# A change to a kernel

A Trainium2 kernel in raw Bass. Each change is traced through the code before it is run; then its result is given, and at the end why.

## The inputs

From the reference program:

~~~python
kernel_name = 'mk_decoder_preln_d4_seqx_r8_0bc415'
~~~

The reference program's inputs, by name, type and shape:

~~~text
x: float32 [8, 56, 128]
ctx_1024: float32 [8, 1500, 128]
mask_BxS2_ik0: int32 [8, 1500]
L0_attn_in_proj_w: float32 [384, 128]
L0_attn_in_proj_b: float32 [384]
L0_attn_out_w: float32 [128, 128]
L0_attn_out_b: float32 [128]
L0_attn_lin1_w: float32 [512, 128]
L0_attn_lin1_b: float32 [512]
L0_attn_lin2_w: float32 [128, 512]
L0_attn_lin2_b: float32 [128]
L0_attn_ln1_g: float32 [128]
L0_attn_ln1_b: float32 [128]
L0_attn_ln2_g: float32 [128]
L0_attn_ln2_b: float32 [128]
L0_xattn_Wq: float32 [128, 128]
L0_xattn_Wkv: float32 [256, 128]
L0_xattn_Wout: float32 [128, 128]
L0_ffn_ln_g: float32 [128]
L0_ffn_ln_b: float32 [128]
L0_ffn_Wq: float32 [128, 1024]
L0_ffn_Wk: float32 [128, 1024]
L0_ffn_Wv: float32 [128, 1024]
L0_ffn_q_scale: float32 [16, 1, 64]
L0_ffn_k_scale: float32 [16, 1, 64]
L0_ffn_Wo: float32 [1024, 128]
L0_ffn_gate_w: float32 [128, 8]
L0_ffn_gate_b: float32 [8]
L0_ffn_w1: float32 [8, 128, 512]
L0_ffn_b1: float32 [8, 512]
L0_ffn_w2: float32 [8, 512, 128]
L0_ffn_b2: float32 [8, 128]
L1_attn_norm1_w: float32 [128]
L1_attn_Wq: float32 [128, 128]
L1_attn_Wk: float32 [128, 128]
L1_attn_Wv: float32 [128, 128]
L1_attn_beta_w: float32 [128, 1]
L1_attn_beta_b: float32 [1]
L1_attn_Wo: float32 [128, 128]
L1_attn_alpha_logit: float32 [128]
L1_attn_norm2_w: float32 [128]
L1_attn_w_gate: float32 [128, 256]
L1_attn_w_up: float32 [128, 256]
L1_attn_w_down: float32 [256, 128]
L1_ffn_Wg: float32 [128, 8]
L1_ffn_W1: float32 [8, 128, 512]
L1_ffn_b1: float32 [8, 512]
L1_ffn_W2: float32 [8, 512, 128]
L1_ffn_b2: float32 [8, 128]
L2_attn_w_norm: float32 [128]
L2_attn_W_in: float32 [512, 128]
L2_attn_W_dt: float32 [256, 256]
L2_attn_b_dt: float32 [256]
L2_attn_W_out: float32 [128, 256]
L2_xattn_q_w: float32 [128, 128]
L2_xattn_q_b: float32 [128]
L2_xattn_k_w: float32 [128, 128]
L2_xattn_k_b: float32 [128]
L2_xattn_v_w: float32 [128, 128]
L2_xattn_v_b: float32 [128]
L2_ffn_weight: float32 [128, 128]
L3_attn_time_decay: float32 [64]
L3_attn_time_first: float32 [64]
L3_attn_W_key: float32 [64, 128]
L3_attn_W_value: float32 [64, 128]
L3_attn_W_output: float32 [128, 64]
L3_attn_W_shift: float32 [128, 128]
L3_attn_shift_gate: float32 [128]
L3_attn_ln_w: float32 [128]
L3_attn_ln_b: float32 [128]
L3_xattn_Wq: float32 [128, 128]
L3_xattn_bq: float32 [128]
L3_xattn_Wk: float32 [128, 128]
L3_xattn_bk: float32 [128]
L3_xattn_Wv: float32 [128, 128]
L3_xattn_bv: float32 [128]
L3_xattn_Wo: float32 [128, 128]
L3_xattn_bo: float32 [128]
L3_ffn_router: float32 [128, 8]
L3_ffn_experts_gate: float32 [8, 128, 64]
L3_ffn_experts_up: float32 [8, 128, 64]
L3_ffn_experts_down: float32 [8, 64, 128]
L3_ffn_shared_gate: float32 [128, 128]
L3_ffn_shared_up: float32 [128, 128]
L3_ffn_shared_down: float32 [128, 128]
~~~

## The kernel

This version passes the check below. Parts that the changes do not touch are left out, as marked.

~~~python
import concourse.bass as bass
from concourse import mybir
from contextlib import ExitStack
import math
import numpy as np
B, S, D = 8, 56, 128
T = B * S
SK = 1500
KP, KJ = 125, 12
E, F = 8, 512
# ... lines 11 to 16 stand in the diff
    ("ident", 128), ("mean", 128), ("ones", 128), ("half", 128),
    ("fold", S), ("blk8", 16), ("blk16", 32), ("headmask", 16), ("causal", S),
    ("iota", 8), ("reset", T), ("inlow", TT), ("inup", TT), ("offlow", TT), ("upper", TT),
    ("hadamard", 128),
    ("l0a_q", 128), ("l0a_k", 128), ("l0a_v", 128), ("l0a_out", 128), ("l0a_w1", F), ("l0a_w2", F),
    ("l0x_q", 128), ("l0x_qr", 128), ("l0x_k", 128), ("l0x_kr", 128), ("l0x_v", 128), ("l0x_out", 128),
    ("l0f_gate", 8), ("l0f_b1", E * FC),
# ... lines 24 to 52 left out
NBIG = sum(n for _, n in BIG0)
XL = [
    dict(name="l0x", hd=16, G=4, R=32, K1=128, K2=128, halves=1, rope=True, scale=0.25, valid=0),
    dict(name="l2x", hd=8, G=8, R=16, K1=65, K2=97, halves=2, rope=False, scale=1 / math.sqrt(8), valid=1),
    dict(name="l3x", hd=8, G=8, R=16, K1=65, K2=97, halves=2, rope=False, scale=8 ** -0.5, valid=2),
]
MASKROW, SHIFTROW = 64, 96
def slots(cfg):
    two = cfg["halves"] == 2
    out = []
    for s in range(KJ):
        scores = [2 * s, 2 * s + 1] if two else [s]
        if two:
            maxima = [3 * (s - 1) + k for k in range(3)] if 1 <= s <= 8 else []
        else:
            maxima = [2 * (s - 3) + k for k in range(2)] if 3 <= s <= 8 else []
        other = []
        if s < 3:
            other = [("V", s)] + ([("F", 0)] if s == 0 else [])
        elif cfg["rope"] and s < 6:
            other = [("T", s - 3)]
        elif cfg["rope"] and s < 9:
            other = [("K", s - 6), ("R", s - 6)]
        elif cfg["rope"] and s == 9:
            other = [("G", 0)]
        elif s < 6:
            other = [("K", s - 3)]
        if s == 9:
            other = other + [("DG", 0)]
# ... lines 82 to 87 stand in the diff
    def at(self, L, b, k=0):
        return b * self.per[L] + (B * sum(self.per[:L]) + k)
UNITS = Count(KJ, 2 * KJ, 2 * KJ)
MAXES = Count(12, 24, 24)
ONE, THREE, SHIFTS = Count(1, 1, 1), Count(3, 3, 3), Count(1, 2, 2)
LAG = 3
KUSES = Count(6, 3, 3)
# ... lines 95 to 97 left out
NORM_AT = {name: n + 1 for n, (name, _) in enumerate(NORMS)}
MEAN_AT = {name: sum(c for _, c in NORMS[:n + 1]) for n, (name, _) in enumerate(NORMS)}
def build(nc, small, big0, big1, ctx, mrow, mcol, rope, out, scratch):
    f32, f16, bf16 = mybir.dt.float32, mybir.dt.float16, mybir.dt.bfloat16
    i32, u32 = mybir.dt.int32, mybir.dt.uint32
    ALU, ACT, AX = mybir.AluOpType, mybir.ActivationFunctionType, mybir.AxisListType
    kscr, qscr, mscr, cscr = scratch
    es = ExitStack()
    with es:
# ... lines 107 to 109 left out
        def sem(name):
            if name not in made:
                made[name] = es.enter_context(nc.semaphore(name))
            return made[name]
        W = sb("W", [128, NSMALL])
        WB = sb("WB", [128, NBIG])
        def w(name, a=0, n=None, p=128, p0=0):
            o, m = LATE_AT[name] if name in LATE_AT else AT[name]
            return (WB if name in LATE_AT else W)[p0:p, o + a:o + a + (m - a if n is None else n)]
# ... lines 119 to 124 left out
        X = w("x")
        IDN = w("ident")
        Y = sb("Y", [128, T])
        Z = sb("Z", [128, T])
        XC = sb("XC", [128, T])
        SQ = sb("SQ", [128, T])
        RS = sb("RS", [128, T])
        KS = sb("KS", [128, 2, 12000 + 288], f16)
        KS32 = KS[:, :, :].rearrange("p a n -> p (a n)").bitcast(f32)
        R = sb("R", [128, 2 * KJ * D + 2 * SK + SK])
        CT = R[0:KP, 0:2 * KJ * D].rearrange("p (a j d) -> p a j d", a=2, j=KJ)
        KHL = R[:, 2 * KJ * D:2 * KJ * D + 2 * SK].bitcast(f16).rearrange(
            "p (a h n) -> p a h n", a=2, h=2)
        CTT = R[:, 2 * KJ * D + 2 * SK:]
        VA = sb("VA", [KP, 2, KJ * 264], f16)
        QS = sb("QS", [128, 2, 1024], f16)
        QH = sb("QH", [128, 2, T], f16)
        PH = sb("PH", [KP, 4, 8, SP2], f16)
        PL = sb("PL", [KP, 4, 8, SP2], f16)
        PR = (XC, SQ)
        MX = sb("MX", [128, 2, 24])
        MM = sb("MM", [128, 2, 8])
        DG = sb("DG", [128, 1024], f16)
        RD = sb("RD", [128, 2, 8])
        OM = sb("OM", [128, 2, 2, 128])
        VC = sb("VC", [KP, 2, KJ])
        VALID = sb("VALID", [KP, 3, B, KJ])
        AO = sb("AO", [128, 1 + B, S])
        GC = sb("GC", [128, B, 128])
        SEL96 = sb("SEL96", [128, 128], f16)
        ONE16 = sb("ONE16", [128, KP], f16)
        IDH = sb("IDH", [128, 128], f16)
        PS = es.enter_context(nc.psum_tensor("PS", [128, 8, 512], f32))
# ... lines 158 to 160 left out
        def link(eng, name, ins):
            chains[name] = chains.get(name, 0) + 1
            ins.then_inc(sem(name), 1)
            eng.wait_ge(sem(name), chains[name])
        def one(i):
            return bass.ds(i, 1)
# ... lines 167 to 169 left out
        V, A, G, PE = nc.vector, nc.scalar, nc.gpsimd, nc.tensor
        def mm(out_, l, r, start=True, stop=True, skip=False):
            return PE.matmul(out_, l, r, start=start, stop=stop, skip_group_check=skip)
        CLEAR = 1
        def norm_pe(pe, name, src, ready):
            if dict(NORMS)[name]:
                pe.wait_ge(*ready)
                mm(bank(0), w("mean"), src).then_inc(sem("mean_ready"), 1)
            pe.wait_ge(sem("square_ready"), NORM_AT[name])
            mm(bank(1), w("mean"), SQ[:, :]).then_inc(sem("var_ready"), 1)
        def norm_act(act, name, src, eps, ready=None):
            if dict(NORMS)[name]:
                act.wait_ge(sem("centred"), MEAN_AT[name])
                src = XC[:, :]
            else:
                act.wait_ge(*ready)
            A.activation(SQ[:, :], src, ACT.Square).then_inc(sem("square_ready"), 1)
            act.wait_ge(sem("var_ready"), NORM_AT[name])
            link(act, "act_chain", A.activation(RS[:, :], bank(1), ACT.Ln, bias=eps))
            A.activation(RS[:, :], RS[:, :], ACT.Exp, scale=-0.5).then_inc(sem("rstd_ready"), 1)
        def norm_dve(dve, name, src, dst, gain=None, shift=None):
            if dict(NORMS)[name]:
                dve.wait_ge(sem("mean_ready"), MEAN_AT[name])
                V.tensor_tensor(XC[:, :], src, bank(0), ALU.subtract).then_inc(sem("centred"), 1)
                src = XC[:, :]
            dve.wait_ge(sem("rstd_ready"), NORM_AT[name])
            if gain is None:
                V.tensor_tensor(dst, src, RS[:, :], ALU.mult).then_inc(sem("norm_ready"), 1)
            elif shift is None:
                V.scalar_tensor_tensor(dst, src, gain, RS[:, :], ALU.mult, ALU.mult).then_inc(sem("norm_ready"), 1)
# ... lines 200 to 202 left out
        def normed(eng, name):
            eng.wait_ge(sem("norm_ready"), NORM_AT[name])
        def x_is(n):
            return sem("x_ready"), n + 1
# ... lines 207 to 214 left out
        def l0a_pe(pe):
# ... lines 216 to 224 left out
            def scores(b):
# ... lines 226 to 256 left out
        def l0a_act(act):
            norm_act(act, "l0a", X, 1e-5)
            act.wait_ge(sem("l0a_proj"), 2)
            A.activation(k0, bank(3), ACT.Identity, bias=w("l0a_bk")).then_inc(sem("l0a_kv"), 1)
            act.wait_ge(sem("l0a_proj"), 3)
            A.activation(v0.rearrange("p (a n) -> p a n", a=2), PS[0:S, 4:6, :], ACT.Copy).then_inc(sem("l0a_kv"), 1)
            for b in range(B):
                act.wait_ge(sem("l0a_less"), b + 1)
                A.activation(SM[0:S, b % 2, :], SM[0:S, b % 2, :], ACT.Exp).then_inc(sem("l0a_exp"), 1)
            act.wait_ge(sem("l0a_pv"), B)
            for n in range(2):
                A.activation(OG[:, n * 512:(n + 1) * 512], PS[0:S, 2 + n, :], ACT.Gelu).then_inc(sem("l0a_gelu"), 1)
            norm_act(act, "l0a_1", None, 1e-5)
            for f in range(FC):
                act.wait_ge(sem("l0a_up"), f + 1)
                A.activation(H4[:, f, :], bank((2, 3, 6, 7)[f]), ACT.Gelu, bias=w("l0a_b1", f, 1)).then_inc(sem("l0a_h"), 1)
# ... lines 273 to 281 left out
        def l0a_dve(dve):
# ... lines 283 to 285 left out
            def less(b):
# ... lines 287 to 291 left out
                V.tensor_tensor(SM[0:S, b % 2, :].rearrange("p (a h t) -> p a h t", a=2, h=8), ps,
                                bc(M16.rearrange("p (a h) -> p a h", a=2).unsqueeze(3), S, 2, 8, S),
                                ALU.subtract).then_inc(sem("l0a_less"), 1)
            less(0)
            for b in range(B):
# ... lines 297 to 301 left out
                link(dve, "dve_chain", V.tensor_reduce(
                    D16, SM[0:S, b % 2, :].rearrange("p (h t) -> p h t", h=16), AX.X, ALU.add))
# ... lines 304 to 318 left out
        ROPE_K = KS[:, 0, 6144:6144 + 6000].bitcast(f32)
        ROPE_Q = sb("ROPE_Q", [128, 2, S])
        SR = sb("SR", [128, 2, 512], f16)
        KT = KS[:, 1, 6144:6144 + 6000].bitcast(f32).rearrange("p (c r n) -> p c r n", c=3, r=2)
# ... lines 323 to 327 left out
        def folds(L, n):
            return L * (B + 1) + n
        CTX = R[:, 0:2 * SK].rearrange("p (a k) -> p a k", a=2)
        def features(L, u):
            return CTX[:, u, :] if L else CTT
        K_HALF = [(4, 5, 5), (0, 5, 5)]
        Q_DMAS, C_DMAS = (8, 8, 8), (1, 1, 1)
        def va(cfg, u):
            return VA[:, u, 0:KJ * cfg["G"] * (4 * cfg["hd"] + 1)].rearrange(
                "p (j g n) -> p j g n", j=KJ, g=cfg["G"])
        def ks(cfg, u, k=128):
            return KS[0:k, u, 0:cfg["G"] * SK].rearrange("p (g n) -> p g n", g=cfg["G"])
        def qs(cfg, u):
            return QS[:, u, 0:cfg["G"] * 128].rearrange("p (g h t) -> p g h t", g=cfg["G"], h=2)
        def steps(eng, L, step):
            step(-1, 0, -2, False, False, True)
            step(-1, 1, -1, False, True, True)
            with eng.Fori(0, 3) as i:
                for u in range(2):
# ... lines 347 to 352 stand in the diff
            sp.wait_ge(sem("q_split"), L + 1)
            sp.dma_start(qscr, QH[:, :, :]).then_inc(sem("q_out"), 16)
            sp.wait_ge(sem("q_out"), 16 * (L + 1))
            def stack_k(i, u, b, half):
                gs = cfg["G"] // cfg["halves"]
                g0 = half * gs
                done = sem(f"k_in{u}{half}")
                for n in range(4):
                    sp.dma_start(ks(cfg, u)[cfg["R"] * n:cfg["R"] * (n + 1), g0:g0 + gs, :],
                                 kscr[u, :, n % 2, :].rearrange("(g p) n -> p g n", p=cfg["R"])[:, g0:g0 + gs, :]
                                 ).then_inc(done, 16)
                if cfg["valid"]:
                    sp.dma_start(ks(cfg, u)[MASKROW:MASKROW + 1, g0:g0 + gs, :],
                                 bc(mscr[cfg["valid"] - 1, one(b), :].unsqueeze(1), 1, gs, SK)).then_inc(done, 16)
            def step(i, u, b, has_d, has_c, has_b):
                if has_b:
                    ic, uc = later(i, u, 2)
                    if L == 0:
                        if has_d:
                            sp.wait_ge(sem("t_ready"), THREE.at(L, b + 1))
                            sp.wait_ge(sem("g_ready"), ONE.at(L, b + 1))
                        sp.dma_start(CT[:, uc, :, :], ctx[one(b + 2)].rearrange("o (p j) d -> (o p) j d", j=KJ)
                                     ).then_inc(sem(f"ctx_in{uc}"), 16)
                    else:
                        if has_d:
                            sp.wait_ge(sem("v_ready"), THREE.at(L, b + 1))
                        sp.dma_start(CTX[:, uc, :], cscr[one(b + 2)].rearrange("o d k -> (o d) k")
                                     ).then_inc(sem(f"ctx_in{uc}"), 16)
                if has_c:
                    ic, uc = later(i, u, 1)
                    if has_d:
                        sp.wait_ge(sem("s_ready"), UNITS.at(L, b, CLEAR))
# ... lines 385 to 389 left out
                    for h in range(2):
                        for n in range(4):
                            r0 = cfg["R"] * n + cfg["hd"] * h
                            src = qscr[:, n // 2, bass.ds((b + 1) * S, S)].rearrange(
                                "(g h p) t -> h p g t", h=2, p=cfg["hd"])[h]
                            sp.dma_start(qs(cfg, uc)[r0:r0 + cfg["hd"], :, h, 0:S], src
                                         ).then_inc(sem(f"q_in{uc}"), 16)
                if has_b:
                    ic, uc = later(i, u, 2)
                    if L == 0:
                        sp.wait_ge(sem("t_copied"), THREE.at(L, b + 3))
                        sp.dma_start(cscr[one(b + 2)].rearrange("o d k -> (o d) k"), CTT).then_inc(sem("ctt_out"), 16)
                    if cfg["rope"]:
                        sp.wait_ge(sem("k_split"), THREE.at(L, b + 3))
                    else:
                        sp.wait_ge(sem("k_free"), KUSES.at(L, b + 3))
                    if has_d:
                        for half in range(cfg["halves"]):
                            sp.wait_ge(sem(f"k_in{u}{half}"), dma_at(L, i, K_HALF[half]))
                    sp.dma_start(kscr[uc], KHL[:, uc, :, :]).then_inc(sem(f"k_out{uc}"), 16)
                    if cfg["halves"] == 2:
                        sp.wait_ge(sem(f"k_out{uc}"), dma_at(L, ic, C_DMAS))
                        if has_d:
                            sp.wait_ge(sem("s_ready"), UNITS.at(L, b, KJ + CLEAR))
                        stack_k(ic, uc, b + 2, 0)
            for b in range(-2, B - 1):
                step(b // 2, b % 2, b, b >= 0, b >= -1, b < B - 2)
            if L == 0:
# ... lines 418 to 424 stand in the diff
            mm(bank(2), w(nm + "_q"), Y[:, :]).then_inc(sem("q_proj"), 1)
            if cfg["rope"]:
                mm(bank(3), w(nm + "_qr"), Y[:, :]).then_inc(sem("q_proj"), 1)
            pe.wait_ge(sem("q_split"), L + 1)
            if L == 0:
                pe.wait_ge(sem("sel_ready"), 1)
# ... lines 431 to 482 stand in the diff
                    for k in range(4):
                        g = half * 4 + k
                        dst = PS[0:KP, 3 + m % 3, k * 112:(k + 1) * 112].rearrange("p (h t) -> p h t", h=2)
                        last = mm(dst, ks(cfg, u, cfg["K2"])[:, g, j * KP:(j + 1) * KP],
                                  qs(cfg, u)[0:cfg["K2"], g, :, 0:S], True, not cfg["rope"])
                        if cfg["rope"]:
# ... lines 489 to 491 left out
                def pv_unit(m):
                    half, j = divmod(m, KJ)
                    pe.wait_ge(sem("l_ready"), UNITS.at(L, b, m + 1 + 2))
                    for k in range(4):
                        g = half * 4 + k
                        mm(PS[:, 6, g * wide:(g + 1) * wide], PH[:, m % 4, 2 * k:2 * k + 2, :],
                           va(cfg, u)[:, j, g, :], j == 0 and g == 0, False, True)
                        last = mm(PS[:, 6, g * wide:g * wide + 2 * hd + 1], PL[:, m % 4, 2 * k:2 * k + 2, :],
                                  va(cfg, u)[:, j, g, 0:2 * hd + 1], False, j == KJ - 1, True)
                    last.then_inc(sem("p_ready"), 1)
                def max_unit(c):
                    g, third = divmod(c, 3)
                    if c == 0:
                        pe.wait_ge(sem(f"q_in{u1}"), dma_at(L, i1, Q_DMAS))
# ... lines 506 to 513 stand in the diff
                    pe.wait_ge(sem("sh_copied"), SHIFTS.at(L, b + 1))
                units = 12 * cfg["halves"]
                for scores, maxima, other in slots(cfg):
                    if has_d:
                        for m in scores:
                            score_unit(m)
                            if m >= LAG:
                                pv_unit(m - LAG)
                    if has_c:
                        for c in maxima:
# ... lines 524 to 542 stand in the diff
                i1, u1 = later(i, u, 1)
                i2, u2 = later(i, u, 2)
                for scores, maxima, other in slots(cfg):
                    if has_d:
                        for m in scores:
                            act.wait_ge(sem("s_ready"), UNITS.at(L, b, m + 1 + CLEAR))
                            act.wait_ge(sem("p_ready"), UNITS.at(L, b, m - 3 + 4))
                            A.activation(PH[:, m % 4, :, 0:S],
                                         PS[0:KP, 3 + m % 3, 0:T].rearrange("p (h t) -> p h t", h=8), ACT.Exp)
                            act.wait_ge(sem("l_ready"), UNITS.at(L, b, m - 1 + 2))
                            A.activation(PR[m % 2][0:KP, :], PS[0:KP, 3 + m % 3, 0:T], ACT.Exp
                                         ).then_inc(sem("e_ready"), 1)
                    for kind, c in other:
                        if kind == "T" and has_b:
                            act.wait_ge(sem("t_ready"), THREE.at(L, b + 2, c + 1))
# ... lines 558 to 582 stand in the diff
                def by_token(k):
                    return bc(ROPE_Q[:, k, :].unsqueeze(1), 128, B, S)
                dve.wait_ge(sem("rope_in"), 48)
                dve.wait_ge(sem("q_proj"), 1)
                link(dve, "dve_chain", V.tensor_tensor(Z[:, :].rearrange("p (b t) -> p b t", b=B),
                     bank(2).rearrange("p (b t) -> p b t", b=B), by_token(0), ALU.mult))
                dve.wait_ge(sem("q_proj"), 2)
# ... lines 590 to 592 left out
                link(dve, "dve_chain", V.tensor_scalar(Z[:, :], Z[:, :], cfg["scale"], None, ALU.mult))
            else:
                dve.wait_ge(sem("q_proj"), L + 2)
                link(dve, "dve_chain", V.tensor_scalar(Z[:, :], bank(2), w(nm + "_bq"), cfg["scale"], ALU.add, ALU.mult))
            link(dve, "dve_chain", V.tensor_copy(QH[:, 0, :], Z[:, :]))
            V.tensor_tensor(QH[:, 1, :], Z[:, :], QH[:, 0, :], ALU.subtract).then_inc(sem("q_split"), 1)
            def step(i, u, b, has_d, has_c, has_b):
# ... lines 600 to 614 stand in the diff
                            dst = va(cfg, u1)
                            if c == 0:
                                V.tensor_copy(VC[:, u1:u1 + 1, :], VALID[:, cfg["valid"], one(b + 1), :]
                                              ).then_inc(sem("valid_here"), 1)
# ... lines 619 to 625 stand in the diff
                            dve.wait_ge(sem("v_high"), THREE.at(L, b + 1, c + 1))
                            V.tensor_tensor(dst[:, 4 * c:4 * c + 4, :, 2 * hd + 1:wide], v, high, ALU.subtract
# ... lines 628 to 636 stand in the diff
                                    dve.wait_ge(sem("k_split"), THREE.at(L, b + 1, c + 1))
                                dve.wait_ge(sem("k_ready"), KUSES.at(L, b + 2, 2 * c + r + 1))
                                V.tensor_tensor(KT[:, c, r, :], src, ROPE_K[:, r * SK + c * 500:r * SK + (c + 1) * 500],
                                                ALU.mult).then_inc(sem("k_free"), 1)
                            else:
                                dve.wait_ge(sem("kh_ready"), THREE.at(L - 1, b + 2, c + 1))
                                V.scalar_tensor_tensor(KHL[:, u2, 1, c * 500:(c + 1) * 500], src, w(nm + "_bk"),
# ... lines 644 to 650 stand in the diff
                            V.tensor_tensor(DG[:, 0:G_ * 128].rearrange("p (g n) -> p g n", g=G_),
                                            bc(IDH[:, :].unsqueeze(1), 128, G_, 128),
                                            bc(MM[:, u1, 0:G_].unsqueeze(2), 128, G_, 128), ALU.mult
                                            ).then_inc(sem("dg_ready"), 1)
                if has_d:
                    pv = PS[:, 6, 0:G_ * wide].rearrange("p (g n) -> p g n", g=G_)
                    om = OM[:, u, :, :].rearrange("p a (g n) -> p a g n", g=G_)
                    dve.wait_ge(sem("p_ready"), UNITS.at(L, b + 1, 4))
                    V.reciprocal(RD[:, u, 0:G_], pv[:, :, 2 * hd])
                    V.tensor_copy(om[:, 0], pv[:, :, 0:2 * hd]).then_inc(sem("om_half"), 1)
                    dve.wait_ge(sem("om_half"), OM_STEPS.at(L, b, 1))
                    V.tensor_tensor(om[:, 1], bc(w("blk8" if hd == 8 else "blk16").unsqueeze(1), 128, G_, 2 * hd),
                                    bc(RD[:, u, 0:G_].unsqueeze(2), 128, G_, 2 * hd), ALU.mult)
                    V.tensor_tensor(om[:, 0], om[:, 0], pv[:, :, 2 * hd + 1:wide], ALU.add).then_inc(sem("om_half"), 1)
                    dve.wait_ge(sem("om_half"), OM_STEPS.at(L, b, 2))
# ... lines 666 to 690 stand in the diff
                                pool.wait_ge(sem(f"k_out{u2}"), dma_at(L, i, C_DMAS))
                            G.tensor_tensor(hi, KT[:, c, 0, :], KT[:, c, 1, :], ALU.add).then_inc(sem("k_high"), 1)
                            pool.wait_ge(sem("k_high"), THREE.at(L, b + 2, c + 1))
                            G.tensor_tensor(KT[:, c, 0, :], KT[:, c, 0, :], KT[:, c, 1, :], ALU.add
                                            ).then_inc(sem("k_whole"), 1)
                            pool.wait_ge(sem("k_whole"), THREE.at(L, b + 2, c + 1))
                            G.tensor_tensor(lo, KT[:, c, 0, :], hi, ALU.subtract).then_inc(sem("k_split"), 1)
            steps(pool, L, step)
        def l0x_end_pe(pe):
            pe.wait_ge(sem("f_copied"), folds(0, B + 1))
            mm(bank(2), w("l0x_out"), AO[:, 1:, :]).then_inc(sem("l0x_o"), 1)
# ... lines 702 to 705 left out
        GB = KS32[:, 0:E * T].rearrange("p (e t) -> p e t", e=E)
        HR = KS32[:, 4096:4096 + 3 * T].rearrange("p (a t) -> p a t", a=3)
# ... lines 708 to 712 left out
        def moe_pe(pe, nm, hin):
            pe.wait_ge(sem("router_cf"), ROUTER_AT[nm])
            for e in range(E):
                if e >= 2:
                    pe.wait_ge(sem("moe_gb"), MOE_AT[nm] * E + e - 1)
                mm(bank(2 + e % 2), bc(w("ident", e, 1, 8), 8, 128), CF[:, :]).then_inc(sem("moe_bc"), 1)
            def down(m):
                pe.wait_ge(sem("moe_hg"), MOE_AT[nm] * E * FC + m + 1)
                mm(bank(6), wb("w2", m * 128, 128), HR[:, m % 3, :], m == 0, False).then_inc(sem("moe_dn"), 1)
            pe.wait_ge(sem("moe_gb"), MOE_AT[nm] * E + E)
            for m in range(E * FC):
                if m >= 4:
                    pe.wait_ge(sem("moe_hid"), MOE_AT[nm] * E * FC + m - 3)
# ... lines 726 to 730 left out
            mm(bank(6), w(nm + "_b2", 0, 128, 8), CF[:, :], False, True).then_inc(sem("moe_sum"), 1)
        def moe_act(act, nm, func):
            for m in range(E * FC):
                act.wait_ge(sem("moe_up"), MOE_AT[nm] * E * FC + m + 1)
                if m >= 3:
                    act.wait_ge(sem("moe_dn"), MOE_AT[nm] * E * FC + m - 2)
                A.activation(HR[:, m % 3, :], bank(2 + m % 4), func, bias=w(nm + "_b1", m, 1)
                             ).then_inc(sem("moe_hid"), 1)
        def moe_dve(dve, nm):
            for e in range(E):
                dve.wait_ge(sem("moe_bc"), MOE_AT[nm] * E + e + 1)
                V.tensor_copy(GB[:, e, :], bank(2 + e % 2)).then_inc(sem("moe_gb"), 1)
            dve.wait_ge(sem("moe_gb"), MOE_AT[nm] * E + E)
            for m in range(E * FC):
                dve.wait_ge(sem("moe_hid"), MOE_AT[nm] * E * FC + m + 1)
                V.tensor_tensor(HR[:, m % 3, :], HR[:, m % 3, :], GB[:, m // FC, :], ALU.mult
                                ).then_inc(sem("moe_hg"), 1)
        def router_pe(pe, nm, hin, weights, bias=None):
# ... lines 749 to 754 left out
        def to_experts_pe(pe, nm, mats):
            pe.wait_ge(sem("router_route"), ROUTER_AT[nm])
# ... lines 757 to 762 left out
        def softmax_dve(dve, nm, top=False):
            dve.wait_ge(sem("router_logits"), ROUTER_AT[nm])
            link(dve, "dve_chain", V.tensor_copy(TK[:, 0], PS[0:TT, 7, 0:32].rearrange("p (j e) -> p j e", j=NT)))
            link(dve, "dve_chain", V.tensor_reduce(TS[:, 0, :], TK[:, 0], AX.X, ALU.max))
            V.tensor_tensor(TK[:, 1], TK[:, 0], col(0), ALU.subtract).then_inc(sem("router_gless"), 1)
# ... lines 768 to 776 left out
            dve.wait_ge(sem("router_gexp"), ROUTER_AT[nm])
            link(dve, "dve_chain", V.tensor_reduce(TS[:, 1, :], TK[:, 1], AX.X, ALU.add))
            link(dve, "dve_chain", V.reciprocal(TS[:, 1, :], TS[:, 1, :]))
        def softmax_act(act, nm):
            act.wait_ge(sem("router_gless"), ROUTER_AT[nm])
            A.activation(TK[:, 1], TK[:, 1], ACT.Exp).then_inc(sem("router_gexp"), 1)
# ... lines 783 to 789 left out
        def l0f_pe(pe):
# ... lines 791 to 810 left out
            def scores(b):
# ... lines 812 to 854 left out
        def l0f_act(act):
            norm_act(act, "l0f", X, 1e-5)
            norm_act(act, "l0f_1", None, 1e-5)
            def inverse(m):
# ... lines 859 to 862 left out
                A.activation(RR[:, m % 2, :], RR[:, m % 2, :], ACT.Exp, scale=-0.5).then_inc(sem("l0f_rs"), 1)
            for m in range(16):
# ... lines 865 to 867 left out
                A.activation(RQ[:, m % 2, :], bank(2 + m % 2), ACT.Square).then_inc(sem("l0f_sq"), 1)
# ... lines 869 to 871 left out
            for b in range(B):
# ... lines 873 to 878 left out
                A.activation(SB2[:, b % 2, :], SB2[:, b % 2, :], ACT.Exp).then_inc(sem("l0f_e"), 1)
# ... lines 880 to 886 left out
        def l0f_pool(pool):
            pool.wait_ge(*x_is(2))
            G.memset(QK[:, 0:8, :, S:SP2], 0.0).then_inc(sem("l0f_clear"), 1)
        def l0f_dve(dve):
# ... lines 891 to 899 left out
            def less(b):
# ... lines 901 to 908 left out
                V.tensor_tensor(s, s, bc(m8.unsqueeze(2), 128, 8, S), ALU.subtract).then_inc(sem("l0f_sb"), 1)
# ... lines 910 to 990 left out
        def l1a_act(act):
# ... lines 992 to 994 left out
            A.activation(SQ[:, :], bank(2), ACT.Square).then_inc(sem("l1a_ksq"), 1)
            act.wait_ge(sem("l1a_proj"), 2)
            A.activation(AL[:, 0:1], w("l1a_alpha"), ACT.Sigmoid).then_inc(sem("l1a_gates"), 1)
            A.activation(lbt, bank(3), ACT.Sigmoid, bias=w("l1a_bb")).then_inc(sem("l1a_gates"), 1)
            act.wait_ge(sem("l1a_kss"), 1)
            A.activation(lnr, bank(6), ACT.Sqrt).then_inc(sem("l1a_norm"), 1)
            norm_act(act, "l1a_2", Z[:, :], 1e-6, (sem("l1a_sb"), 13))
            for n in range(2):
                act.wait_ge(sem("l1a_mlp"), 2 * n + 2)
                A.activation(piece(n), bank(2 + n), ACT.Silu).then_inc(sem("l1a_silu"), 1)
        def l1a_dve(dve):
# ... lines 1006 to 1023 left out
            def done(k):
# ... lines 1025 to 1080 left out
        def l1x_act(act):
            norm_act(act, "l1x", X, 1e-5)
            act.wait_ge(sem("l1x_less"), 1)
            A.activation(LX, LX, ACT.Exp, scale=1 / math.sqrt(D)).then_inc(sem("l1x_e"), 1)
        def l1x_dve(dve):
# ... lines 1086 to 1089 left out
            V.tensor_tensor(LX.rearrange("p (a b n) -> p a b n", a=2, b=4), LXP,
                            bc(m8.rearrange("p (a b) -> p a b", a=2).unsqueeze(3), S, 2, 4, 128),
                            ALU.subtract).then_inc(sem("l1x_less"), 1)
# ... lines 1093 to 1154 left out
        def l2a_act(act):
            norm_act(act, "l2a", X, 1e-5)
            norm_act(act, "l2a_1", Y[:, :], 1e-5, (sem("norm_ready"), NORM_AT["l2a"]))
            for n in range(4):
                act.wait_ge(sem("l2a_uz"), n + 1)
                A.activation(r(n), bank(2 + n), ACT.Silu).then_inc(sem("l2a_silu"), 1)
            for n in range(2):
                act.wait_ge(sem("l2a_dt"), n + 1)
                A.activation(r(4 + n), bank(6 + n), ACT.Sigmoid, bias=w("l2a_bdt", n, 1)).then_inc(sem("l2a_lam"), 1)
# ... lines 1164 to 1176 left out
        def l2x_end_dve(dve):
            dve.wait_ge(sem("f_copied"), folds(1, B + 1))
# ... lines 1179 to 1183 left out
        def l2f_pe(pe):
# ... lines 1185 to 1190 left out
            PE.transpose(PS[:, 3, 0:128], R[:, 512:640], IDN).then_inc(sem("l2f_t"), 1)
# ... lines 1192 to 1239 left out
        def l3a_act(act):
            A.activation(GD[:, 0:1], w("l3a_gate"), ACT.Sigmoid).then_inc(sem("l3a_vecs"), 1)
            A.activation(GD[0:ST, 2:3], w("l3a_first", p=ST), ACT.Exp).then_inc(sem("l3a_vecs"), 1)
            A.activation(GD[0:ST, 3:4], w("l3a_decay", p=ST), ACT.Exp).then_inc(sem("l3a_vecs"), 1)
# ... lines 1244 to 1246 left out
            A.activation(R[0:ST, 0:T], bank(3, T, ST), ACT.Sigmoid).then_inc(sem("l3a_sig"), 1)
            act.wait_ge(sem("l3a_sig"), 1)
            act.wait_ge(sem("l3a_neg"), 1)
            A.activation(R[0:ST, 0:T], R[0:ST, 0:T], ACT.Exp, scale=VEC[0:ST, 0:1]).then_inc(sem("l3a_sig"), 1)
# ... lines 1251 to 1273 left out
        def l3x_end_dve(dve):
            dve.wait_ge(sem("f_copied"), folds(2, B + 1))
# ... lines 1276 to 1305 left out
        def l3f_act(act):
            norm_act(act, "l3f", X, 1e-5)
            softmax_act(act, "l3f")
            for n in range(5):
# ... lines 1310 to 1312 left out
                A.activation(r(2 * (n % 2)), bank(2 if n % 2 else 5), ACT.Silu).then_inc(sem("l3f_silu"), 1)
# ... lines 1314 to 1335 left out
        KT32 = VA[:, 0, 0:2 * B * KJ].bitcast(i32)
        R16 = R[0:8, SK:2 * SK].bitcast(f16).rearrange("p (v k) -> p v k", v=2)
        @block.sync
        def _(sp):
# ... lines 1340 to 1342 left out
            sp.dma_start(R[0:8, 0:SK].bitcast(i32), mrow).then_inc(sem("mask_in"), 16)
            sp.dma_start(KT32, mcol).then_inc(sem("mask_in"), 16)
            for n in range(2):
                sp.dma_start(ROPE_K[:, n * SK:(n + 1) * SK], rope[:, n * SK:(n + 1) * SK]).then_inc(sem("rope_in"), 16)
            sp.dma_start(ROPE_Q[:, :, :], rope[:, 2 * SK:2 * SK + 2 * S].rearrange("p (a t) -> p a t", a=2)
# ... lines 1348 to 1357 left out
            if LAYERS > 5:
                sp.wait_ge(*x_is(3))
# ... lines 1360 to 1366 left out
            sp.wait_ge(*x_is(LAYERS))
# ... lines 1368 to 1370 left out
        def _(pool):
            for ap, value in ((SEL96[:, :], 0.0), (ONE16[:, :], 1.0), (QS[:, :, :], 0.0), (PH[:, :, :, :], 1.0),
                              (PL[:, :, :, :], 0.0), (OM[:, 1, :, :], 0.0)):
                link(pool, "pool_chain", G.memset(ap, value))
            G.memset(SEL96[:, 96:97], 1.0).then_inc(sem("sel_ready"), 1)
            pool.wait_ge(sem("sel_ready"), 1)
            pool.sem_inc(sem("pool_ready"), 1)
            pool.sem_inc(sem("om_ready"), 1)
            pool.sem_inc(sem("qs_clear"), 1)
            pool_layers = [l0a_pool, lambda e: x_pool(e, 0), l0f_pool, None, None, None, None,
                           lambda e: x_pool(e, 1), None, None, lambda e: x_pool(e, 2), None]
            for layer in pool_layers[:LAYERS]:
                if layer:
# ... lines 1384 to 1390 stand in the diff
            V.tensor_copy(IDH[:, :], IDN)
            dve.wait_ge(sem("mask_in"), 32)
            V.tensor_scalar(R16[:, 0, :], R[0:8, 0:SK].bitcast(i32), 0.0, -BIG, ALU.is_gt, ALU.mult
                            ).then_inc(sem("mask_rows"), 1)
            V.tensor_scalar(R16[:, 1, :], R[0:8, 0:SK].bitcast(i32), 0.0, -BIG, ALU.is_equal, ALU.mult
                            ).then_inc(sem("mask_rows"), 1)
            cols = KT32.rearrange("p (b j) -> p b j", b=B)
# ... lines 1398 to 1407 left out
        def _(act):
            act.sem_inc(sem("e_ready"), 3)
            A.preload_act_table_set("natural_log_exp_and_others")
            act.wait_ge(*x_is(0))
# ... lines 1412 to 1415 left out
        def _(pe):
            pe.sem_inc(sem("s_ready"), CLEAR)
            pe.sem_inc(sem("p_ready"), 4)
# ... lines 1419 to 1423 left out
def constants():
    c = {}
    eye = np.eye(128, dtype=np.float32)
    c["ident"] = eye
    c["mean"] = np.full((128, 128), 1 / 128, np.float32)
    c["ones"] = np.ones((128, 128), np.float32)
    c["half"] = np.kron(np.eye(2), np.ones((64, 64))).astype(np.float32)
    row = np.arange(128)
    c["fold"] = (row[:, None] % SP2 == np.arange(S)[None]).astype(np.float32)
    c["blk8"] = (row[:, None] // SP2 == np.arange(16)[None] // 8).astype(np.float32)
    c["blk16"] = (row[:, None] // SP2 == np.arange(32)[None] // 16).astype(np.float32)
    c["headmask"] = (row[:, None] // 8 == np.arange(16)[None]).astype(np.float32)
    q = row[:, None] % SP2
    c["causal"] = np.where((np.arange(S)[None] > q) & (q < S), -1e9, 0).astype(np.float32)
    c["iota"] = np.tile(np.arange(8, dtype=np.float32), (128, 1))
    c["reset"] = np.tile((np.arange(T) % S != 0).astype(np.float32), (128, 1))
    t, s = row[:, None], np.arange(TT)[None]
    same, near = t // S == s // S, t // 7 == s // 7
    c["inlow"] = -((t > s) & near).astype(np.float32)
    c["inup"] = -((t < s) & near).astype(np.float32)
# ... lines 1444 to 1450 left out
def rope_tables():
# ... lines 1452 to 1458 left out
    order = (np.arange(KP)[None, :] * KJ + np.arange(KJ)[:, None]).reshape(-1)
    parts = [cos[:, order], sin[:, order], cos[:, :S], sin[:, :S]]
    return np.ascontiguousarray(np.concatenate([np.tile(a, (8, 1)) for a in parts], 1), dtype=np.float32)
# ... lines 1462 to 1539 left out
~~~

## The check

Each version is built for the chip and then run in the instruction-level simulator with its race detector on. The run must end, and the outputs must be finite and agree with the reference within bounds. A version can fail by a data race, a semaphore race, a deadlock, NaN or inf, wrong values, a read of memory that it has not written, or a refusal by the build. The simulator fills memory that was never written with NaN and refuses most reads of bytes that still belong to an earlier tile.

## Change 1, to the kernel above

~~~diff
--- before.py
+++ after.py
@@ -11,6 +11,7 @@
 FC = F // 128
 TT, NT = 112, 4
 SP2 = 64
+ONE_ONE = float(np.array([1, 1], np.float16).view(np.float32)[0])
 BIG = 60000.0
 SMALL = [
     ("x", T),
@@ -82,6 +83,9 @@
         out.append((scores, maxima, other))
     out.append(([], [], [("SH", c) for c in range(cfg["G"] // 4)]))
     return out
+def short_banks(cfg):
+    order = [use for _, _, other in slots(cfg) for use in other if use[0] != "DG"]
+    return {use: (7, 2)[n % 2] for n, use in enumerate(order)}
 class Count:
     def __init__(self, *per):
         self.per = per
@@ -347,6 +351,10 @@
                     step(i, u, i * 2 + u, True, True, True)
             step(3, 0, 6, True, True, False)
             step(3, 1, 7, True, False, False)
+        def low_unit(eng, unit, L, b, m):
+            eng.wait_ge(sem("e_ready"), UNITS.at(L, b, m + 1 + 3))
+            unit.tensor_tensor(PL[:, m % 4, :, 0:S], PR[m % 2][0:KP, :].rearrange("p (h t) -> p h t", h=8),
+                               PH[:, m % 4, :, 0:S], ALU.subtract).then_inc(sem("l_ready"), 1)
         def x_sp(sp, L):
             cfg = XL[L]
             sp.wait_ge(sem("qs_clear"), L + 1)
@@ -418,7 +426,7 @@
                 sp.wait_ge(sem("ctt_out"), 16 * B)
         def x_pe(pe, L):
             cfg = XL[L]
-            nm, hd = cfg["name"], cfg["hd"]
+            nm, hd, banks = cfg["name"], cfg["hd"], short_banks(cfg)
             wide = 4 * hd + 1
             norm_pe(pe, nm, X, x_is((1, 7, 10)[L]))
             normed(pe, nm)
@@ -431,52 +439,55 @@
             def step(i, u, b, has_d, has_c, has_b):
                 i1, u1 = later(i, u, 1)
                 i2, u2 = later(i, u, 2)
-                before = []
+                before = {7: [], 2: []}
                 if has_d:
-                    before = [(sem("sh_copied"), SHIFTS.at(L, b + 1))]
+                    before[7] = [(sem("sh_copied"), SHIFTS.at(L, b + 1))]
+                    before[2] = [(sem("g_copied"), ONE.at(L, b + 2))] if cfg["rope"] and has_c else before[7][:]
                 elif has_c:
-                    before = [(sem("g_copied"), ONE.at(L, 1)) if cfg["rope"] else (sem("k_free"), KUSES.at(L, 1))]
-                def use7(kind, c):
-                    for k in before:
+                    before[7] = [(sem("k_free"), KUSES.at(L, 1))]
+                    before[2] = [(sem("g_copied"), ONE.at(L, 1)) if cfg["rope"] else before[7][0]]
+                def short(kind, c):
+                    n = banks[kind, c]
+                    for k in before[n]:
                         pe.wait_ge(*k)
                     if kind == "V":
                         if L == 0:
                             pe.wait_ge(sem("t_copied"), THREE.at(L, b + 2))
                         for k in range(4):
                             j = 4 * c + k
-                            last = mm(PS[0:KP, 7, k * 128:(k + 1) * 128], features(L, u1)[:, j * KP:(j + 1) * KP],
+                            last = mm(PS[0:KP, n, k * 128:(k + 1) * 128], features(L, u1)[:, j * KP:(j + 1) * KP],
                                       w(nm + "_v"))
                         last.then_inc(sem("v_ready"), 1)
-                        before[:] = [(sem("v_copied"), THREE.at(L, b + 1, c + 1))]
+                        before[n] = [(sem("v_copied"), THREE.at(L, b + 1, c + 1))]
                     elif kind == "T":
                         if c == 0:
                             pe.wait_ge(sem(f"ctx_in{u2}"), dma_at(L, i2, C_DMAS))
                         for k in range(4):
-                            last = PE.transpose(PS[:, 7, k * KP:(k + 1) * KP], CT[:, u2, 4 * c + k, :], IDN[0:KP, 0:KP])
+                            last = PE.transpose(PS[:, n, k * KP:(k + 1) * KP], CT[:, u2, 4 * c + k, :], IDN[0:KP, 0:KP])
                         last.then_inc(sem("t_ready"), 1)
-                        before[:] = [(sem("t_copied"), THREE.at(L, b + 2, c + 1))]
+                        before[n] = [(sem("t_copied"), THREE.at(L, b + 2, c + 1))]
                     elif kind in "KR":
                         if L == 0:
                             pe.wait_ge(sem("t_copied"), THREE.at(L, b + 2, c + 1))
                         elif c == 0:
                             pe.wait_ge(sem(f"ctx_in{u2}"), dma_at(L, i2, C_DMAS))
-                        mm(PS[:, 7, 0:500], w(nm + ("_k" if kind == "K" else "_kr")),
+                        mm(PS[:, n, 0:500], w(nm + ("_k" if kind == "K" else "_kr")),
                            features(L, u2)[:, c * 500:(c + 1) * 500]).then_inc(sem("k_ready"), 1)
-                        n = 2 * c + (kind == "R") + 1 if cfg["rope"] else c + 1
-                        before[:] = [(sem("k_free"), KUSES.at(L, b + 2, n))]
+                        done = 2 * c + (kind == "R") + 1 if cfg["rope"] else c + 1
+                        before[n] = [(sem("k_free"), KUSES.at(L, b + 2, done))]
                     elif kind == "G":
                         for j in range(KJ):
-                            last = mm(PS[:, 7, 0:128], CT[:, u2, j, :], CT[:, u2, j, :], j == 0, j == KJ - 1)
+                            last = mm(PS[:, n, 0:128], CT[:, u2, j, :], CT[:, u2, j, :], j == 0, j == KJ - 1)
                         last.then_inc(sem("g_ready"), 1)
-                        before[:] = [(sem("g_copied"), ONE.at(L, b + 3))]
+                        before[n] = [(sem("g_copied"), ONE.at(L, b + 3))]
                     elif kind == "SH":
                         pe.wait_ge(sem("dg_ready"), ONE.at(L, b + 2))
-                        mm(PS[:, 7, :], SEL96[:, :], DG[:, c * 512:(c + 1) * 512]).then_inc(sem("sh_ready"), 1)
-                        before[:] = [(sem("sh_copied"), SHIFTS.at(L, b + 1, c + 1))]
+                        mm(PS[:, n, :], SEL96[:, :], DG[:, c * 512:(c + 1) * 512]).then_inc(sem("sh_ready"), 1)
+                        before[n] = [(sem("sh_copied"), SHIFTS.at(L, b + 1, c + 1))]
                     elif kind == "F":
                         pe.wait_ge(sem("om_ready"), ONE.at(L, b, CLEAR))
-                        mm(PS[:, 7, 0:S], OM[:, 1 - u, 1, :], w("fold")).then_inc(sem("f_ready"), 1)
-                        before[:] = [(sem("f_copied"), folds(L, b + 1))]
+                        mm(PS[:, n, 0:S], OM[:, 1 - u, 1, :], w("fold")).then_inc(sem("f_ready"), 1)
+                        before[n] = [(sem("f_copied"), folds(L, b + 1))]
                 def score_unit(m):
                     half, j = divmod(m, KJ)
                     pe.wait_ge(sem("e_ready"), UNITS.at(L, b, m - 2 + 3))
@@ -506,8 +517,8 @@
                         pe.wait_ge(sem(f"k_in{u1}0"), dma_at(L, i1, K_HALF[0]))
                     if c == 12:
                         pe.wait_ge(sem(f"k_in{u1}1"), dma_at(L, i1, K_HALF[1]))
-                    pe.wait_ge(sem("m_done"), MAXES.at(L, b + 1, c - 2 + 3))
-                    mm(PS[:, third, 0:500], QS[0:cfg["K1"], u1, g * 128:(g + 1) * 128],
+                    pe.wait_ge(sem("m_done"), MAXES.at(L, b + 1, c - 1 + 2))
+                    mm(PS[:, c % 2, 0:500], QS[0:cfg["K1"], u1, g * 128:(g + 1) * 128],
                        ks(cfg, u1, cfg["K1"])[:, g, third * 500:(third + 1) * 500]).then_inc(sem("m_ready"), 1)
                 if has_d:
                     pe.wait_ge(sem("v_copied"), THREE.at(L, b + 1))
@@ -524,19 +535,19 @@
                             max_unit(c)
                     for kind, c in other:
                         if kind != "SH" and {"V": has_c, "F": has_d, "DG": False}.get(kind, has_b):
-                            use7(kind, c)
+                            short(kind, c)
                 for k in range(LAG):
                     if has_d:
                         pv_unit(units - LAG + k)
                     if has_c and k < cfg["G"] // 4:
-                        use7("SH", k)
+                        short("SH", k)
             steps(pe, L, step)
             pe.wait_ge(sem("f_copied"), folds(L, B))
             pe.wait_ge(sem("om_ready"), ONE.at(L, B, CLEAR))
-            mm(PS[:, 7, 0:S], OM[:, 1, 1, :], w("fold")).then_inc(sem("f_ready"), 1)
+            mm(PS[:, 2, 0:S], OM[:, 1, 1, :], w("fold")).then_inc(sem("f_ready"), 1)
         def x_act(act, L):
             cfg = XL[L]
-            nm = cfg["name"]
+            nm, banks = cfg["name"], short_banks(cfg)
             norm_act(act, nm, None, 1e-5)
             act.wait_ge(sem("pool_ready"), 1)
             def step(i, u, b, has_d, has_c, has_b):
@@ -558,25 +569,25 @@
                             if c == 0 and has_c:
                                 act.wait_ge(sem("v_ready"), THREE.at(L, b + 1, 3))
                                 act.wait_ge(sem("ctt_out"), (b + 2) * 16)
-                            A.activation(CTT[:, c * 500:(c + 1) * 500], PS[:, 7, 0:500], ACT.Copy
+                            A.activation(CTT[:, c * 500:(c + 1) * 500], PS[:, banks[kind, c], 0:500], ACT.Copy
                                          ).then_inc(sem("t_copied"), 1)
                         if kind == "K" and has_b and not cfg["rope"]:
                             act.wait_ge(sem("k_ready"), KUSES.at(L, b + 2, c + 1))
                             if has_d:
                                 act.wait_ge(sem(f"k_out{u2}"), dma_at(L, i, C_DMAS))
-                            A.activation(KHL[:, u2, 0, c * 500:(c + 1) * 500], PS[:, 7, 0:500], ACT.Identity,
-                                         bias=w(nm + "_bk")).then_inc(sem("kh_ready"), 1)
+                            A.activation(KHL[:, u2, 0, c * 500:(c + 1) * 500], PS[:, banks[kind, c], 0:500],
+                                         ACT.Identity, bias=w(nm + "_bk")).then_inc(sem("kh_ready"), 1)
                         if kind == "G" and has_b:
                             act.wait_ge(sem("g_ready"), ONE.at(L, b + 3))
-                            A.activation(GC[:, one(b + 2), :], PS[:, 7:8, 0:128], ACT.Copy).then_inc(sem("g_copied"), 1)
+                            A.activation(GC[:, one(b + 2), :], PS[:, one(banks[kind, c]), 0:128], ACT.Copy).then_inc(sem("g_copied"), 1)
                         if kind == "SH" and has_c:
                             act.wait_ge(sem("sh_ready"), SHIFTS.at(L, b + 1, c + 1))
                             row = SR[96:97, u1, :] if cfg["rope"] else QS[96:97, u1, c * 512:(c + 1) * 512]
-                            A.activation(row, PS[96:97, 7, :], ACT.Copy).then_inc(sem("sh_copied"), 1)
+                            A.activation(row, PS[96:97, banks[kind, c], :], ACT.Copy).then_inc(sem("sh_copied"), 1)
             steps(act, L, step)
         def x_dve(dve, L):
             cfg = XL[L]
-            nm, G_, hd = cfg["name"], cfg["G"], cfg["hd"]
+            nm, G_, hd, banks = cfg["name"], cfg["G"], cfg["hd"], short_banks(cfg)
             wide = 4 * hd + 1
             norm_dve(dve, nm, X, Y[:, :])
             if cfg["rope"]:
@@ -600,15 +611,13 @@
                 i1, u1 = later(i, u, 1)
                 i2, u2 = later(i, u, 2)
                 for scores, maxima, other in slots(cfg):
-                    if has_d:
+                    if has_d and L == 0:
                         for m in scores:
-                            dve.wait_ge(sem("e_ready"), UNITS.at(L, b, m + 1 + 3))
-                            V.tensor_tensor(PL[:, m % 4, :, 0:S], PR[m % 2][0:KP, :].rearrange("p (h t) -> p h t", h=8),
-                                            PH[:, m % 4, :, 0:S], ALU.subtract).then_inc(sem("l_ready"), 1)
+                            low_unit(dve, V, L, b, m)
                     if has_c:
                         for c in maxima:
                             dve.wait_ge(sem("m_ready"), MAXES.at(L, b + 1, c + 1))
-                            V.tensor_reduce(MX[:, u1, c:c + 1], PS[:, c % 3, 0:500], AX.X, ALU.max
+                            V.tensor_reduce(MX[:, u1, c:c + 1], PS[:, c % 2, 0:500], AX.X, ALU.max
                                             ).then_inc(sem("m_done"), 1)
                     for kind, c in other:
                         if kind == "V" and has_c:
@@ -619,7 +628,7 @@
                                 dve.wait_ge(sem("valid_here"), ONE.at(L, b + 2))
                                 V.tensor_copy(dst[:, :, :, 2 * hd], bc(VC[:, u1, :].unsqueeze(2), KP, KJ, G_))
                             dve.wait_ge(sem("v_ready"), THREE.at(L, b + 1, c + 1))
-                            v = PS[0:KP, 7, :].rearrange("p (j g n) -> p j g n", j=4, g=G_)
+                            v = PS[0:KP, banks[kind, c], :].rearrange("p (j g n) -> p j g n", j=4, g=G_)
                             high = dst[:, 4 * c:4 * c + 4, :, 0:2 * hd]
                             V.tensor_tensor(high, v, bc(VC[:, u1, 4 * c:4 * c + 4].unsqueeze(2).unsqueeze(3),
                                                         KP, 4, G_, 2 * hd), ALU.mult).then_inc(sem("v_high"), 1)
@@ -628,9 +637,9 @@
                                             ).then_inc(sem("v_copied"), 1)
                         if kind == "F" and has_d:
                             dve.wait_ge(sem("f_ready"), folds(L, b + 1))
-                            V.tensor_copy(AO[:, one(b), :], PS[:, 7:8, 0:S]).then_inc(sem("f_copied"), 1)
+                            V.tensor_copy(AO[:, one(b), :], PS[:, one(banks[kind, c]), 0:S]).then_inc(sem("f_copied"), 1)
                         if kind in "KR" and has_b:
-                            src = PS[:, 7, 0:500]
+                            src = PS[:, banks[kind, c], 0:500]
                             if cfg["rope"]:
                                 r = int(kind == "R")
                                 if has_c and r == 0:
@@ -644,7 +653,7 @@
                                                        KHL[:, u2, 0, c * 500:(c + 1) * 500], ALU.add, ALU.subtract
                                                        ).then_inc(sem("k_free"), 1)
                         if kind == "DG" and has_c:
-                            dve.wait_ge(sem("m_done"), MAXES.at(L, b + 2, 3))
+                            dve.wait_ge(sem("m_done"), MAXES.at(L, b + 2, 2))
                             V.tensor_reduce(MM[:, u1, 0:G_], MX[:, u1, 0:3 * G_].rearrange("p (g c) -> p g c", c=3),
                                             AX.X, ALU.max, negate=True).then_inc(sem("mm_done"), 1)
                             dve.wait_ge(sem("mm_done"), ONE.at(L, b + 2))
@@ -666,25 +675,27 @@
                     V.tensor_tensor(om[:, 1], om[:, 0], om[:, 1], ALU.mult).then_inc(sem("om_ready"), 1)
             steps(dve, L, step)
             dve.wait_ge(sem("f_ready"), folds(L, B + 1))
-            V.tensor_copy(AO[:, B:B + 1, :], PS[:, 7:8, 0:S]).then_inc(sem("f_copied"), 1)
+            V.tensor_copy(AO[:, B:B + 1, :], PS[:, 2:3, 0:S]).then_inc(sem("f_copied"), 1)
         def x_pool(pool, L):
             cfg = XL[L]
+            if L == 1:
+                pool.wait_ge(*x_is(6))
+                for u in range(2):
+                    link(pool, "pool_chain", G.memset(KS32[64:128, u * 6144:u * 6144 + 4 * SK], 0.0))
+                    link(pool, "pool_chain", G.memset(KS32[96:97, u * 6144:u * 6144 + 4 * SK], ONE_ONE))
+                    link(pool, "pool_chain", G.memset(QS[:, u, :], 0.0))
+                    link(pool, "pool_chain", G.memset(QS[64:65, u, :], BIG))
             if L:
                 pool.wait_ge(*x_is((1, 7, 10)[L]))
-                if L == 1:
-                    for u in range(2):
-                        link(pool, "pool_chain", G.memset(KS[64:128, u, 0:8 * SK], 0.0))
-                        link(pool, "pool_chain", G.memset(KS[96:97, u, 0:8 * SK], 1.0))
-                        link(pool, "pool_chain", G.memset(QS[:, u, :], 0.0))
-                        link(pool, "pool_chain", G.memset(QS[64:65, u, :], BIG))
                 pool.sem_inc(sem("qs_clear"), 1)
-            if not cfg["rope"]:
-                return
             def step(i, u, b, has_d, has_c, has_b):
                 i2, u2 = later(i, u, 2)
                 for scores, maxima, other in slots(cfg):
+                    if has_d and L:
+                        for m in scores:
+                            low_unit(pool, G, L, b, m)
                     for kind, c in other:
-                        if kind == "K" and has_b:
+                        if kind == "K" and has_b and L == 0:
                             hi, lo = (KHL[:, u2, r, c * 500:(c + 1) * 500] for r in range(2))
                             pool.wait_ge(sem("k_free"), KUSES.at(L, b + 2, 2 * c + 2))
                             if has_d:
@@ -1384,7 +1395,7 @@
                     layer(pool)
         @block.vector
         def _(dve):
-            dve.sem_inc(sem("m_done"), 3)
+            dve.sem_inc(sem("m_done"), 2)
             dve.sem_inc(sem("l_ready"), 2)
             dve.wait_ge(sem("small_in"), 32)
             dve.sem_inc(sem("x_ready"), 1)
~~~

### Trace

1. The hunks in order.
- `ONE_ONE`: two fp16 ones viewed as one fp32.
- `short_banks`: maps each non-DG use to PSUM bank 7 or 2.
- `low_unit`: the PL subtraction becomes a helper taking an engine; it touches PR, PH, PL, `e_ready`, `l_ready`.
- `x_pe`: `before` becomes one list per bank; `short` replaces `use7`; max units use banks `c % 2`; the `m_done` threshold is rewritten with the same value; the final F goes to bank 2.
- `x_act`, `x_dve`: reads go through `banks`; DVE does the low units only at L=0; DG waits with 2.
- `x_pool`: the L=1 memsets move to `x_is(6)` and use KS32; pool runs steps for every L, with low units at L>0.
- `m_done` starts at 2.

2. Bank map. For L=0 the order is V0 F V1 V2 T0 T1 T2 K0 R0 K1 R1 K2 R2 G SH0. Counting from 0 with (7,2): V0=7, F=2, V1=7, V2=2, T0=7, T1=2, T2=7, every K=2, every R=7, G=2, SH0=7. For L=1,2: V0=7, F=2, V1=7, V2=2, K0=7, K1=2, K2=7, SH0=2, SH1=7. PE, ACT and DVE compute the same dictionary, and the final F is hard-coded to 2 on both sides.

3. Does every first use of a bank in a step wait for that bank's last reader? L=0, b=-2: both lists are empty. Bank 2 held the q projection, which DVE reads before `q_split`, and PE waits `pe.wait_ge(sem("q_split"), L + 1)`. Within the step T0(7), T1(2), T2(7, waits T0's copy), K0(2, waits T1's copy), up to R2(7) and G(2). The last users are R2 with k_free 6 and G with g_copied 1.

4. L=0, b=-1: `before[7]` is `KUSES.at(0,1)` = 6, which is R2's count. `before[2]` is `ONE.at(0,1)` = 1, which is G's. Skipping F leaves bank 2 for V2, which is covered. The step ends with SH0 on 7 (sh_copied 1) and G on 2 (g_copied 2). At b=0 `before[7]` is `SHIFTS.at(0,1)` = 1 and `before[2]` is `ONE.at(0,2)` = 2; both agree. At b=5 G leaves g_copied 8, and b=6 waits `ONE.at(0,8)` = 8.

5. The weak place is L=0, b=7. Step 6 has no has_b, so bank 2's last user there is V2, not G, yet `before[2]` takes `before[7][:]`, the sh_copied of bank 7. Can F overwrite V2 while DVE reads it? Step 7 begins with `pe.wait_ge(sem("v_copied"), THREE.at(L, b + 1))` = 24, the third V of batch 7. That covers bank 2. Then the tail waits `folds(L, B)`, F's own copy from step 7, before the last write into bank 2.

6. L=1. b=-2 uses K0(7), K1(2), K2(7). b=-1 waits `KUSES.at(1,1)` = 3+48 = 51 for both banks, all three K. DVE increments k_free after waiting for `kh_ready`, so ACT's read of the same bank is covered too, and the two readers never overlap. Ends with SH0(2), SH1(7); b=0 waits `SHIFTS.at(1,1)` = 2+8 = 10, both copies. b=6 has no K but still ends on SH0 and SH1, so b=7 matches. L=2 has the same shape.

7. Max units. With `m_done` started at 2, unit c waits for base + c + 1, so c-1 reductions done, units 0 to c-2. Bank `c % 2` last held c-2. c=2 waits for unit 0. At c=0 of a later batch, base-1 reductions are done and bank 0 last held unit base-2; 12 and 24 are even, so parity carries over. DG waits `MAXES.at(L, b+2, 2)`, every reduction of the batch plus 2. The `third` slice of KS still comes from divmod. Banks 0 and 1 are free of the norm by `normed(pe, nm)`.

8. Could two max banks or the reordering deadlock? In slot s PE issues scores, pv, maxima, shorts; DVE runs low (L=0), maxima, shorts. The third max in a slot needs the first reduction of that slot, which DVE reaches after slot s-1's shorts, all issued by PE earlier. At L=0 DVE's low unit needs ACT's exp, whose s_ready PE issued before the maxima. F needs `om_ready` from the previous step. No cycle appears.

9. Low units on GpSimd at L>0. Operands are PR (XC, SQ), PH and PL, all SBUF, which respects the Trainium skill's rule that GPSIMD cannot access PSUM. PL reuse: ACT waits p_ready `m - 3 + 4`, so pv m-4 is done before the exp whose e_ready the pool waits for. PR reuse: ACT waits l_ready `m - 1 + 2`, units through m-2. PE's pv waits m+1+2. These waits name the semaphore, so the new incrementer serves them.

10. Do two engines on `l_ready` mix? DVE adds 2 and L=0's 96. Pool's first increment follows an L=1 exp, long after layer 1 ended. ACT's first L=1 wait is 97, met by 98 from L=0. Increments of the two engines are ordered by the layers.

11. DVE lost its e_ready waits at L>0; did anything else lean on them? VA[u1] rewrite: the previous step ended with DVE waiting p_ready for all of batch b-1. DG rewrite: `m_ready` comes from PE matmuls after SH of the previous step, and the Trainium skill says matmuls complete in program order. KHL low half: `kh_ready` comes after ACT's k_out wait. XC for the next norm: the last pv waited for l_ready, and p_ready reaches DVE.

12. The memset views. KS has 12288 fp16 per u, so 6144 fp32; `u * 6144` to +6000 is exactly the old 0:12000 fp16 range, last end 12144 of 12288. ONE_ONE is 0x3C003C00, an ordinary fp32, so each half reads as fp16 1.0. Partition 96 is set after 64:128 through `link`, so the order holds. qs_clear is raised afterwards, and SP waits on it before writing KS and QS.

13. Moving them to `x_is(6)`: layer 5 has ended, so earlier GB and HR use of KS32 is past. Layer 6 (l2a) now overlaps these memsets. Its printed ACT lines use `r(n)`, Y, banks and SQ; the definition of `r` and l2a's PE and DVE lines are left out. No printed l2a line names KS or QS. Pool has no layer work at 3 to 6, so waiting there blocks nobody.

14. Remaining operands: `PS[:, one(bank), 0:S]` replaces `7:8` with an equal [128,1,S] shape; `done` replaces the old `n`, so `before[n]` keeps the bank. G's 12-matmul accumulation stays alone in bank 2.

15. Weighing: every printed bank handover and count closes. The riskiest new access is F into bank 2 at b=7 of L=0, closed by `pe.wait_ge(sem("v_copied"), THREE.at(L, b + 1))`. The remaining doubt is l2a's unseen use of KS or QS, which would be a race. The forecast is a pass.

Verdict before the run: it passes the check (chance of passing: 83 in 100).

### Result

The version passed the check.

## Why change 1 passed

A near version deadlocked:

~~~text
DeadlockException: Deadlock detected!
simulate(): machine quiescent with 10 timeline(s) still parked — deadlock:
  Core 0: DVE waits for an instruction of its own.
  The program has branches, so an instruction said to be still to come may never run.
  Core 0: DVE is stuck at I-1692 (TensorReduce, kernel.py:657): m_done (Sem142) is 14 and must be >= 15. DVE I-1764 (TensorReduce, kernel.py:620) would add 1, but comes 28 instructions after this wait, on the same engine; 227 more instructions would add to it.
[cut]
~~~

From that version to this one:

~~~diff
--- before.py
+++ after.py
@@ -654,5 +654,5 @@
                                                        ).then_inc(sem("k_free"), 1)
                         if kind == "DG" and has_c:
-                            dve.wait_ge(sem("m_done"), MAXES.at(L, b + 2, 3))
+                            dve.wait_ge(sem("m_done"), MAXES.at(L, b + 2, 2))
                             V.tensor_reduce(MM[:, u1, 0:G_], MX[:, u1, 0:3 * G_].rearrange("p (g c) -> p g c", c=3),
                                             AX.X, ALU.max, negate=True).then_inc(sem("mm_done"), 1)
~~~

The easiest break is the `m_done` accounting, where going from three max banks to two must shift the seed and the DG wait together. DVE now seeds with `dve.sem_inc(sem("m_done"), 2)`. PE waits `c - 1 + 2`, so reductions 0 to c-2 are done and bank `c % 2`, last used by c-2, is free. DG waits `MAXES.at(L, b + 2, 2)`.

At L=0, b=-1 the twelve reductions of the first batch bring the count to 2 + 12 = 14, and `MAXES.at(0, 1, 2)` is 12 + 2 = 14: met exactly.

The near version kept 3 there. Its message says `m_done (Sem142) is 14 and must be >= 15`. The next reduction, DVE I-1764, stands 28 instructions behind the wait on the same engine, so DVE waits for itself. The rule comes from the code's counts and the message: a wait may not exceed the seed plus the increments that can come before it.

The new bank pair holds as well. At b=7 of L=0, F overwrites bank 2 after V2, and `pe.wait_ge(sem("v_copied"), THREE.at(L, b + 1))` requires 24, the last copy of that batch. No run shows either line of the PE side removed (not run).

The trace in hindsight. The forecast was right. Step 7 decided it: seed 2, PE threshold base + c + 1, and the DG wait at the batch's reductions plus 2, which is the exact line the near version had wrong. Recounted: 14 for DG, 24 for `v_copied`, 51 for `k_free`, 10 for `sh_copied`, 97 against 98 for `l_ready`, and 12144 of 12288 for the memset view.

Step 13 rested on left-out lines: the definition of `r` and the l2a code for PE and DVE. The pass settles, for the simulator, that the early memsets do not race with l2a; it proves nothing about the chip.

To carry over. When a ring of PSUM banks shrinks and its credit semaphore's seed shrinks with it, recompute every threshold on that semaphore, including waits for the whole batch: the seed plus the increments that can come before the wait must reach it.
